# A change to a kernel

A Trainium2 kernel in raw Bass. Each change is traced through the code before it is run; then its result is given, and at the end why.

## The inputs

From the reference program:

~~~python
kernel_name = 'mk_seq_postln_d2_jaxref_r8_38eb13'
~~~

The reference program's inputs, by name, type and shape:

~~~text
L0_attn_hidden_states: float32 [4, 512, 512]
L0_attn_Wq: float32 [512, 512]
L0_attn_Wk: float32 [128, 512]
L0_attn_Wv: float32 [128, 512]
L0_attn_Wo: float32 [512, 512]
L0_ffn_qweight_gu: uint32 [64, 2752]
L0_ffn_qzeros_gu: uint32 [4, 344]
L0_ffn_scales_gu: float32 [4, 2752]
L0_ffn_g_idx_gu: int32 [512]
L0_ffn_qweight_down: uint32 [172, 512]
L0_ffn_qzeros_down: uint32 [10, 64]
L0_ffn_scales_down: float32 [10, 512]
L0_ffn_g_idx_down: int32 [1376]
L1_attn_wq: float32 [4096, 512]
L1_attn_wk: float32 [1024, 512]
L1_attn_wv: float32 [1024, 512]
L1_attn_wo: float32 [512, 4096]
L1_ffn_W_up: float32 [512, 512]
L1_ffn_gate_w: float32 [4, 512]
L1_ffn_expert_bias: float32 [4]
L1_ffn_lora_A: float32 [4, 8, 512]
L1_ffn_lora_B: float32 [4, 512, 8]
~~~

## The kernel

This version passes the check below. Parts that the changes do not touch are left out, as marked.

~~~python
import math
from contextlib import ExitStack
import concourse.bass as bass
from concourse import mybir
ALU = mybir.AluOpType
ACT = mybir.ActivationFunctionType
AX = mybir.AxisListType
F32 = mybir.dt.float32
F32R = mybir.dt.float32r
BF16 = mybir.dt.bfloat16
U32 = mybir.dt.uint32
I32 = mybir.dt.int32
P = 128
D = 512
KC = D // P
NB = 4
S = 512
TT = S // P
EPS = 1e-5
H0 = 32
G0 = 8
HD0 = D // H0
R0 = H0 // G0
KV0 = G0 * HD0
KEEP = 128
TOP = 8
NEG = -3.0e38
INTER = 1376
FT = (INTER + P - 1) // P
GU_GROUPS = 4
DN_GROUPS = 10
TARGET = 124.0
WITHIN = 3.5
PACK = 8
H1 = 32
G1 = 8
R1 = H1 // G1
HD1 = 128
WIN = 64
NW = S // WIN
W1 = (R1 + 2) * HD1
E1 = 4
RK = 8
START = 8
def rows_of(f):
    return min(P, INTER - f * P)
def after(k, unit=1):
    return unit * k + START
class Place:
    def __init__(self, nc, ctx, prefix):
        self.nc, self.ctx, self.prefix = nc, ctx, prefix
        self.owned = []
        ctx.callback(self.release)
    def release(self):
        if self.owned:
            self.nc.clear_and_free_semaphores(self.owned)
            self.nc.all_engine_barrier()
    def sbuf(self, name, shape, dtype=F32):
        return self.ctx.enter_context(self.nc.sbuf_tensor(self.prefix + name, shape, dtype))
    def psum(self, name, shape, dtype=F32):
        return self.ctx.enter_context(self.nc.psum_tensor(self.prefix + name, shape, dtype))
    def sem(self, name):
        s = self.nc.alloc_semaphore(self.prefix + name)
        self.owned.append(s)
        return s
    def sems(self, name, n=2):
        return [self.sem(f"{name}{i}") for i in range(n)]
def bcast(ap, axis, n):
    v = ap.unsqueeze(axis)
    shape = list(v.shape)
    shape[axis] = n
    return v.broadcast_to(shape)
def wait_apart(eng, sem, value, passed):
    eng.wait_ge(sem, value)
    eng.sem_inc(passed, 1)
def start_ahead(eng, *groups):
    for g in groups:
        for s in (g if isinstance(g, list) else [g]):
            eng.sem_inc(s, START)
def dequantise(nc, a, w_gu, w_dn, space):
    CH = 512
    with ExitStack() as ctx:
        m = Place(nc, ctx, "dq_")
        words = space.bitcast(U32)[:, 0:4 * INTER].rearrange("p (s n) -> p s n", s=2)
        shift = m.sbuf("shift", [P, 1], U32)
        iota = m.sbuf("iota", [16, 1])
        gidx_i = m.sbuf("gidx_i", [16, D + INTER], I32)
        gidx = m.sbuf("gidx", [16, D + INTER])
        wrap = m.sbuf("wrap", [16, D + INTER])
        onehot = m.sbuf("onehot", [16, D + INTER])
        scale_gu = m.sbuf("scale_gu", [GU_GROUPS, 2 * INTER])
        scale_dn = m.sbuf("scale_dn", [DN_GROUPS, D])
        zw_gu = m.sbuf("zw_gu", [GU_GROUPS, 2 * INTER // PACK], U32)
        zw_dn = m.sbuf("zw_dn", [DN_GROUPS, D // PACK], U32)
        zi_gu = m.sbuf("zi_gu", [GU_GROUPS, 2 * INTER], U32)
# ... lines 96 to 271 left out
            start_ahead(dve, rotated, low_done)
            dve.wait_ge(weights_in, 16 * (KC + 1))
            half = HD0 // 2
            def rotate(b, t):
                s, k2 = t % 2, b * 2 + t // 2
                dve.wait_ge(projected[s], after(k2 + 1))
                dve.wait_ge(summed[s], after(k2))
                for src, lo, heads, cos in ((ps_q[:, s, :], 0, H0, 0), (ps_kv[:, s, 0:KV0], D, G0, 2)):
                    width = heads * HD0
                    x = src.rearrange("p (h d) -> p h d", d=HD0)
                    c_out = cosed[:, s, lo:lo + width].rearrange("p (h d) -> p h d", d=HD0)
                    s_out = sined[:, s, lo:lo + width].rearrange("p (h d) -> p h d", d=HD0)
                    nc.vector.tensor_tensor(c_out, x, bcast(rope[:, t, cos, :], 1, heads), ALU.mult)
                    nc.vector.tensor_tensor(s_out[:, :, 0:half], x[:, :, half:],
                                            bcast(rope[:, t, cos + 1, 0:half], 1, heads), ALU.mult)
                    nc.vector.tensor_tensor(s_out[:, :, half:], x[:, :, 0:half],
                                            bcast(rope[:, t, cos + 1, half:], 1, heads), ALU.mult)
                last = nc.vector.tensor_copy(v_all[:, b, :, t, :], ps_kv[:, s, KV0:2 * KV0]
                                             .rearrange("p (g d) -> p g d", d=HD0))
                last.then_inc(rotated[s], 1)
            def low_parts(b, t):
                s, k2 = t % 2, b * 2 + t // 2
                dve.wait_ge(high_done[s], after(k2 + 1))
                (qr, kr), (qh, kh), (ql, kl) = roped_views(s), stack_views(s, 0), stack_views(s, 1)
                nc.vector.tensor_tensor(ql.bitcast(F32R), qr, qh, ALU.subtract)
                for i in range(2):
                    last = nc.vector.tensor_tensor(kl[i].bitcast(F32R), kr, kh[i], ALU.subtract)
                last.then_inc(low_done[s], 1)
            with dve.Fori(0, NB) as b:
                for t in range(TT + 1):
                    if t < TT:
                        rotate(b, t)
                    if t >= 1:
                        low_parts(b, t - 1)
        @block.gpsimd
        def _(pool):
            start_ahead(pool, summed)
            with pool.Fori(0, NB) as b:
                for t in range(TT):
                    s, k2 = t % 2, b * 2 + t // 2
                    pool.wait_ge(rotated[s], after(k2 + 1))
                    pool.wait_ge(low_done[s], after(k2))
                    nc.gpsimd.tensor_tensor(roped[:, s, :], cosed[:, s, :], sined[:, s, :], ALU.add)\
                        .then_inc(summed[s], 1)
        @block.scalar
        def _(act):
            start_ahead(act, high_done, evacuated, stored)
            def high_parts(b, t):
                s, k2 = t % 2, b * 2 + t // 2
                act.wait_ge(summed[s], after(k2 + 1))
                act.wait_ge(stack_used[s], after(k2))
                (qr, kr), (qh, kh) = roped_views(s), stack_views(s, 0)
                nc.scalar.activation(qh.bitcast(F32R), qr, ACT.Copy)
                for i in range(2):
                    last = nc.scalar.activation(kh[i].bitcast(F32R), kr, ACT.Copy)
                last.then_inc(high_done[s], 1)
            def evacuate(b, t):
                for g in range(GROUPS):
                    bank, c = group(b, t, g)
                    act.wait_ge(transposed[bank], c + 1)
                    act.wait_ge(stored[bank], after(c, 16))
                    nc.scalar.activation(turned[:, bank, :, :], ps_t[:, bank, :].rearrange("p (k c) -> p k c", c=P),
                                         ACT.Copy).then_inc(evacuated[bank], 1)
                    act.wait_ge(evacuated[bank], after(c + 1))
                    dram, x = (qT_dram, g * GROUP) if g < QB // GROUP else (kT_dram, 0)
                    dst = dram.rearrange("(b k p) (t c) -> b t p k c", b=NB, p=P, t=TT)
                    act.dma_start(dst[b, t][:, x:x + GROUP, :], turned[:, bank, :, :]).then_inc(stored[bank], 16)
            with act.Fori(0, NB) as b:
                for t in range(TT + 1):
                    if t < TT:
                        high_parts(b, t)
                    if t >= 1:
                        evacuate(b, t - 1)
            for s in range(2):
                act.wait_ge(stored[s], after(NB * TT * GROUPS // 2, 16))
def attend_layer0(nc, a, ident, ident16, v_all, qT_dram, kT_dram, o_all):
    PAIRS = NB * G0
    UNITS = 2 * TT
    TURNS = PAIRS // 2
    CHUNKS = TT * (TT + 1) // 2
# ... lines 352 to 358 stand in the diff
        kT = m.sbuf("kT", [P, 2, S], F32R)
        mask32 = m.sbuf("mask32", [P, P])
        mask = m.sbuf("mask", [P, P], BF16)
        exps = [m.sbuf(f"exps{u}", [P, R0, (u % TT + 1) * P]) for u in range(UNITS)]
        scores_sb = [m.sbuf(f"scores{u}", [P, R0, (u % TT + 1) * P]) if u % TT else None for u in range(UNITS)]
        junk = m.sbuf("junk", [P, 2, R0, S], BF16)
        junk_act = m.sbuf("junk_act", [P, 3, R0, S], BF16)
        guess = m.sbuf("guess", [P, TT, 2])
        half = m.sbuf("half", [P, R0])
        iota = m.sbuf("iota", [P, R0, TOP])
        nmax = m.sbuf("nmax", [P, SLOTS, R0])
        stats = m.sbuf("stats", [P, SLOTS, R0, 6])
        thr = m.sbuf("thr", [P, SLOTS, R0])
# ... lines 372 to 378 stand in the diff
        picked = m.sbuf("picked", [P, R0, 2, TOP])
        bound = m.sbuf("bound", [P, R0, 2])
        unsure = m.sbuf("unsure", [P, R0])
        unsure_sum = m.sbuf("unsure_sum", [P, 1])
        unsure_all = m.sbuf("unsure_all", [P, 1])
        unsure_int = m.sbuf("unsure_int", [P, 1], I32)
        rsum = m.sbuf("rsum", [P, SLOTS, R0])
        rinv = m.sbuf("rinv", [P, SLOTS, R0])
        pT = m.sbuf("pT", [P, 2, R0 * P])
        ps_s = m.psum("ps_s", [P, R0, S])
        ps_t = m.psum("ps_t", [P, 2, R0 * P])
        ps_o = m.psum("ps_o", [P, 2, 512])
        consts_in = m.sem("consts_in")
        consts_ready = m.sem("consts_ready")
        heads_in = m.sems("heads_in")
        scored = m.sem("scored")
        stated = m.sem("stated")
        copied = m.sem("copied")
        exped = m.sem("exped")
        moved = m.sems("moved", 5)
        counted = m.sems("counted", 4)
        step_done = m.sem("step_done")
        rated = m.sem("rated")
        chained = m.sem("chained")
        reduced = m.sem("reduced")
        flagged = m.sem("flagged")
        passed = m.sem("passed")
        pool_passed = m.sem("pool_passed")
        kept = m.sem("kept")
        turned = m.sems("turned")
        pT_out = m.sems("pT_out")
        attended = m.sems("attended")
        scaled = m.sem("scaled")
        block = ctx.enter_context(nc.Block())
        def chunk(ii, u, kb):
            local = (u // TT) * CHUNKS + (u % TT) * (u % TT + 1) // 2 + kb
            return local % 2, ii * CHUNKS + local // 2
        def searched(ii, u):
            return ii * SEARCHED + (u // TT) * (TT - 1) + u % TT - 1
        def turns(eng, step):
            def run(ii, u, last):
                def has(stage, ahead):
                    v = u + ahead
                    if v < 0 or (last and v >= UNITS):
                        return
                    if v >= UNITS:
                        stage(ii + 1, v - UNITS)
                    else:
                        stage(ii, v)
                step(has)
            for u in range(-AHEAD, 0):
                run(0, u, False)
            with eng.Fori(0, TURNS - 1) as ii:
                for u in range(UNITS):
                    run(ii, u, False)
            for u in range(UNITS):
                run(TURNS - 1, u, True)
        @block.sync
        def _(sp):
            for dst, src in ((mask32, "causal"), (guess, "guess"), (iota, "iota8")):
                sp.dma_start(dst[:], a[src]).then_inc(consts_in, 16)
            def load(i, s):
                for c in range(R0 // 2):
                    sp.dma_start(qT[:, s, c, :].bitcast(F32), qT_dram[bass.ds((i * 2 + c) * P, P), :]).then_inc(heads_in[s], 16)
                sp.dma_start(kT[:, s, :].bitcast(F32), kT_dram[bass.ds(i * P, P), :]).then_inc(heads_in[s], 16)
            load(0, 0)
            load(1, 1)
            with sp.Fori(1, TURNS) as ii:
                for s in range(2):
                    sp.wait_ge(scored, (ii - 1) * UNITS + (s + 1) * TT)
                    load(ii * 2 + s, s)
        @block.tensor
        def _(pe):
            start_ahead(pe, *attended)
            pe.wait_ge(consts_ready, 4)
            def scores(ii, u):
                s, qt = u // TT, u % TT
                n = ii * UNITS + u
                L = (qt + 1) * P
                if qt == 0:
                    pe.wait_ge(heads_in[s], 16 * (R0 // 2 + 1) * (ii + 1))
                pe.wait_ge(exped, after(n))
                for j in range(R0):
                    rows = slice(j % 2 * (P // 2), (j % 2 + 1) * (P // 2))
                    nc.tensor.matmul(ps_s[:, j, 0:L], qT[rows, s, j // 2, qt * P:(qt + 1) * P],
                                     kT[rows, s, 0:L], start=True, stop=False)
                for j in range(R0):
                    last = nc.tensor.matmul(ps_s[:, j, L - P:L], ident16[:], mask[:], start=False, stop=True)
                last.then_inc(scored, 1)
            def values(ii, u):
                s, slot, qt, i = u % 2, u % SLOTS, u % TT, ii * 2 + u // TT
                n = ii * UNITS + u
                probs = exps[u] if qt == 0 else scores_sb[u]
                pe.wait_ge(kept, n + 1)
                pe.wait_ge(scaled, after(n - 1))
                def attend(kb):
                    bank, c = chunk(ii, u, kb)
                    pe.wait_ge(pT_out[bank], after(c + 1))
                    for j in range(R0):
                        last = nc.tensor.matmul(ps_o[:, s, j * HD0:(j + 1) * HD0], pT[:, bank, j * P:(j + 1) * P],
                                                v_all[:, i, kb, :], start=(kb == 0 and j == 0),
                                                stop=(kb == qt), skip_group_check=True)
                    last.then_inc(attended[bank], 1)
                for kb in range(qt + 1):
                    bank, c = chunk(ii, u, kb)
                    pe.wait_ge(pT_out[bank], after(c))
                    for j in range(R0):
                        last = nc.tensor.transpose(ps_t[:, bank, j * P:(j + 1) * P],
                                                   probs[:, j, kb * P:(kb + 1) * P], ident[:])
                    last.then_inc(turned[bank], 1)
                    if kb >= 1:
# ... lines 490 to 496 stand in the diff
        def _(dve):
            def statistics(ii, u):
                slot, qt, n = u % SLOTS, u % TT, ii * UNITS + u
                dve.wait_ge(scored, n + 1)
                dve.wait_ge(scaled, after(n - AHEAD))
                last = nc.vector.tensor_reduce(nmax[:, slot, :], ps_s[:, :, 0:(qt + 1) * P], AX.X, ALU.max, negate=True)
                for j in range(R0 if qt >= 1 else 0):
                    last = nc.vector.bn_stats(stats[:, slot, j, :], ps_s[:, j, 0:qt * P])
                last.then_inc(stated, 1)
            def count_scores(ii, u, c):
                slot, L = u % SLOTS, (u % TT + 1) * P
                for j in range(R0):
                    last = nc.vector.tensor_scalar(junk[:, c // 4, j, 0:L], scores_sb[slot][:, j, 0:L], thr[:, slot, j:j + 1], None,
                                                   ALU.is_ge, ALU.add, accum_out=count[:, slot, c, j:j + 1])
                return last
            def first_count(ii, u):
                if u % TT == 0:
                    return
                k = searched(ii, u)
                dve.wait_ge(copied, k + 1)
                dve.wait_ge(moved[0], k + 1)
                count_scores(ii, u, 0).then_inc(counted[0], 1)
            def select(ii, u):
                slot, qt, n = u % SLOTS, u % TT, ii * UNITS + u
                L = (qt + 1) * P
                done = [0]
                def settle(last):
                    done[0] += 1
                    last.then_inc(step_done, 1)
                    dve.wait_ge(step_done, done[0])
                if qt == 0:
                    dve.wait_ge(exped, after(n + 1))
                    nc.vector.reciprocal(rinv[:, slot, :], rsum[:, slot, :]).then_inc(kept, 1)
                    return
                k = searched(ii, u)
                dve.sem_clear(step_done)
                wait_apart(dve, exped, after(n + 1), passed)
                dve.wait_ge(moved[4], k + 1)
                last = count_scores(ii, u, 4)
                settle(last)
                nc.vector.tensor_scalar(missing[:], count[:, slot, 4, :], -1.0, float(KEEP), ALU.mult, ALU.add)
                for j in range(R0):
                    row = scores_sb[slot][:, j, 0:L]
                    last = nc.vector.scalar_tensor_tensor(out=row, in0=row, scalar=thr[:, slot, j:j + 1],
                                                          in1=exps[slot][:, j, 0:L], op0=ALU.is_lt, op1=ALU.mult)
                settle(last)
                for j in range(R0):
                    nc.vector.max(top[:, j, 1:TOP + 1], scores_sb[slot][:, j, 0:L])
                last = nc.vector.tensor_tensor(hot[:], iota[:], bcast(missing[:], 2, TOP), ALU.is_equal)
                settle(last)
                for side in range(2):
                    last = nc.vector.tensor_tensor(picked[:, :, side, :], hot[:], top[:, :, side:side + TOP], ALU.mult)
                settle(last)
                settle(nc.vector.tensor_reduce(bound[:], picked[:], AX.X, ALU.add))
                nc.vector.scalar_tensor_tensor(out=unsure[:], in0=bound[:, :, 0], scalar=1.0, in1=bound[:, :, 1],
                                               op0=ALU.mult, op1=ALU.is_le,
                                               accum_out=unsure_sum[:]).then_inc(rated, 1)
                for j in range(R0):
                    row = exps[slot][:, j, 0:L]
                    last = nc.vector.scalar_tensor_tensor(out=scores_sb[slot][:, j, 0:L], in0=row,
                                                          scalar=bound[:, j, 1:2], in1=row, op0=ALU.is_gt,
                                                          op1=ALU.mult, accum_out=rsum[:, slot, j:j + 1])
                settle(last)
            def select_again(slot, L):
                rest = scores_sb[slot]
                done = 0
                dve.sem_clear(step_done)
                for r in range(ROUNDS):
                    if r >= 1:
                        dve.wait_ge(step_done, done)
                    src = exps[slot] if r == 0 else rest
                    for j in range(R0):
                        last = nc.vector.max(top[:, j, 1:TOP + 1], src[:, j, 0:L])
                    last.then_inc(step_done, 1)
                    dve.wait_ge(step_done, done + 1)
                    for j in range(R0):
                        last = nc.vector.match_replace(rest[:, j, 0:L], top[:, j, 1:TOP + 1],
                                                       src[:, j, 0:L], 0.0)
                    last.then_inc(step_done, 1)
                    done += 2
                dve.wait_ge(step_done, done)
                for j in range(R0):
                    last = nc.vector.scalar_tensor_tensor(
                        out=rest[:, j, 0:L], in0=exps[slot][:, j, 0:L], scalar=1.0, in1=rest[:, j, 0:L],
                        op0=ALU.mult, op1=ALU.subtract, accum_out=rsum[:, slot, j:j + 1])
                last.then_inc(step_done, 1)
                dve.wait_ge(step_done, done + 1)
            def finish(ii, u):
                slot, qt = u % SLOTS, u % TT
                if qt == 0:
                    return
                wait_apart(dve, flagged, searched(ii, u) + 1, passed)
                rows = dve.value_load(unsure_int[0:1, 0:1])
                with dve.If(rows > 0):
# ... lines 591 to 599 stand in the diff
        @block.gpsimd
        def _(pool):
            t = nc.gpsimd
            pool.wait_ge(consts_in, 48)
            t.tensor_copy(mask[:], mask32[:]).then_inc(consts_ready, 1)
            t.memset(half[:], 0.5).then_inc(consts_ready, 1)
            t.memset(top[:], 0.0).then_inc(consts_ready, 1)
            t.memset(tmp[:], 0.0).then_inc(consts_ready, 1)
            def chain():
                pool.sem_clear(chained)
                done = [0]
                def settle(last):
                    done[0] += 1
                    last.then_inc(chained, 1)
                    pool.wait_ge(chained, done[0])
                return settle
            def first_guess(ii, u):
                slot, qt = u % SLOTS, u % TT
                if qt == 0:
                    return
# ... lines 620 to 626 stand in the diff
                t.tensor_tensor(dev, dev, dev, ALU.mult)
                t.tensor_scalar(mean, mean, 0.5, 0.0, ALU.mult, ALU.add)
                settle(t.tensor_scalar(var, var, 4.0 / (qt * P), 0.0, ALU.mult, ALU.add))
                settle(t.tensor_tensor(var, var, dev, ALU.add))
                settle(t.tensor_tensor(sd, var, half[:], ALU.pow))
                t.tensor_scalar(slope[:, slot, :], sd, guess[:, qt, 1:2], None, ALU.mult)
                settle(t.tensor_scalar(sd, sd, guess[:, qt, 0:1], None, ALU.mult))
                t.tensor_tensor(thr[:, slot, :], sd, mean, ALU.add).then_inc(moved[0], 1)
            def move(c):
                def stage(ii, u):
                    slot, qt = u % SLOTS, u % TT
                    if qt == 0:
                        return
                    k = searched(ii, u)
                    L = (qt + 1) * P
# ... lines 642 to 648 stand in the diff
                        settle(t.tensor_tensor(by, new, rate, ALU.mult))
                    else:
                        settle(t.tensor_scalar(new, count[:, slot, c, :], -0.5, L / 2 - TARGET, ALU.mult, ALU.add))
                        t.tensor_tensor(by, new, rate, ALU.mult)
                        t.tensor_tensor(outside, new, new, ALU.mult)
                        settle(t.tensor_tensor(turn, new, old, ALU.mult))
                        t.tensor_scalar(outside, outside, WITHIN * WITHIN, 1.0, ALU.is_gt, ALU.mult)
                        settle(t.tensor_scalar(turn, turn, 0.0, -0.5, ALU.is_lt, ALU.mult))
                        settle(t.tensor_tensor(by, by, outside, ALU.mult))
                        t.tensor_tensor(more, by, turn, ALU.mult)
                        settle(t.tensor_tensor(turn, rate, turn, ALU.mult))
                        t.tensor_tensor(rate, rate, turn, ALU.add)
                        settle(t.tensor_tensor(by, by, more, ALU.add))
                    t.tensor_tensor(thr[:, slot, :], thr[:, slot, :], by, ALU.add).then_inc(moved[c + 1], 1)
                return stage
            def flag(ii, u):
                if u % TT == 0:
                    return
                k = searched(ii, u)
                wait_apart(pool, rated, k + 1, pool_passed)
                t.partition_all_reduce(unsure_all[:], unsure_sum[:], P, bass.bass_isa.ReduceOp.add)\
                    .then_inc(reduced, 1)
# ... lines 671 to 682 stand in the diff
            start_ahead(act, exped, pT_out, scaled)
            def exponentials(ii, u):
                slot, qt, n = u % SLOTS, u % TT, ii * UNITS + u
                L = (qt + 1) * P
                act.wait_ge(stated, n + 1)
                if qt >= 1:
                    nc.scalar.activation(scores_sb[slot][:, :, 0:L], ps_s[:, :, 0:L], ACT.Copy).then_inc(copied, 1)
                for j in range(R0):
                    sums = {"accum_out": rsum[:, slot, j:j + 1]} if qt == 0 else {}
                    last = nc.scalar.activation(exps[slot][:, j, 0:L], ps_s[:, j, 0:L], ACT.Exp,
                                                bias=nmax[:, slot, j:j + 1], **sums)
                last.then_inc(exped, 1)
            def count_scores(c):
                def stage(ii, u):
                    slot, qt = u % SLOTS, u % TT
                    if qt == 0:
                        return
                    L = (qt + 1) * P
                    act.wait_ge(moved[c], searched(ii, u) + 1)
                    for j in range(R0):
                        last = nc.scalar.activation(junk_act[:, c - 1, j, 0:L], scores_sb[slot][:, j, 0:L], ACT.Sign,
                                                    bias=thr[:, slot, j:j + 1], scale=-1.0,
# ... lines 705 to 716 stand in the diff
                act.wait_ge(attended[bank], after(c + 1))
                act.wait_ge(kept, ii * UNITS + u + 1)
                for j in range(R0):
                    last = nc.scalar.activation(o_all[:, i, qt, j * HD0:(j + 1) * HD0],
                                                ps_o[:, s, j * HD0:(j + 1) * HD0], ACT.Copy,
# ... lines 722 to 732 stand in the diff
    def __init__(self, m):
        self.res = m.sbuf("res", [P, 2, D])
        self.xn = m.sbuf("xn", [P, 2, D])
        self.stats = m.sbuf("stats", [P, 2, 6])
        self.mv = m.sbuf("mv", [P, 2, 2])
        self.sd = m.sbuf("sd", [P, 2, 1])
        self.rstd = m.sbuf("rstd", [P, 2, 1])
        self.summed = m.sems("n_summed")
        self.stated = m.sems("n_stated")
        self.meaned = m.sems("n_meaned")
        self.rooted = m.sems("n_rooted")
        self.inverted = m.sems("n_inverted")
        self.normed = m.sems("n_normed")
        self.passed = m.sem("n_passed")
        self.pool_passed = m.sem("n_pool_passed")
    def on_dve(self, nc, dve, s, k2, out=None):
        out = self.xn[:, s, :] if out is None else out
        dve.wait_ge(self.summed[s], after(k2 + 1))
        nc.vector.bn_stats(self.stats[:, s, :], self.res[:, s, :]).then_inc(self.stated[s], 1)
        wait_apart(dve, self.stated[s], k2 + 1, self.passed)
        nc.vector.bn_aggr(self.mv[:, s, :], self.stats[:, s, :]).then_inc(self.meaned[s], 1)
        dve.wait_ge(self.rooted[s], k2 + 1)
        nc.vector.reciprocal(self.rstd[:, s, :], self.sd[:, s, :]).then_inc(self.inverted[s], 1)
        dve.wait_ge(self.inverted[s], k2 + 1)
        nc.vector.tensor_scalar(out, self.res[:, s, :], self.mv[:, s, 0:1], self.rstd[:, s, :],
                                ALU.subtract, ALU.mult).then_inc(self.normed[s], 1)
    def on_act(self, nc, act, s, k2, eps):
        act.wait_ge(self.meaned[s], k2 + 1)
        nc.scalar.activation(self.sd[:, s, :], self.mv[:, s, 1:2], ACT.Sqrt, bias=eps[:, 0:1])\
            .then_inc(self.rooted[s], 1)
def project_out0(nc, a, ident, eps, x_all, xT_all):
    with ExitStack() as ctx:
        m = Place(nc, ctx, "o0_")
        w = m.sbuf("w", [P, KC, D])
        rows = m.sbuf("rows", [P, TT, D])
        rowsT = m.sbuf("rowsT", [P, 2, D])
        x = m.sbuf("x", [P, 2, D])
        norm = Norm(m)
        ps_t = m.psum("ps_t", [P, 2, D])
        ps_y = m.psum("ps_y", [P, 2, D])
        ps_n = m.psum("ps_n", [P, 2, D])
        w_in = m.sem("w_in")
        x_in = m.sems("x_in")
        gathered = m.sem("gathered")
        batch_turned = m.sem("batch_turned")
        turned = m.sems("turned")
        rowsT_out = m.sems("rowsT_out")
        projected = m.sems("projected")
        copied = m.sems("copied")
        xn_turned = m.sems("xn_turned")
        xT_out = m.sems("xT_out")
        block = ctx.enter_context(nc.Block())
        o_view = x_all[:].rearrange("p b (g t c) -> p b t g c", g=G0, t=TT)
        x_view = x_all[:].rearrange("p b (t c) -> p b t c", t=TT)
        @block.sync
        def _(sp):
            sp.dma_start(w[:], a["wo0T"].rearrange("(k p) n -> p k n", p=P)).then_inc(w_in, 16)
            src = a["x"].rearrange("(b t p) n -> b t p n", b=NB, t=TT)
            with sp.Fori(0, NB) as b:
                for t in range(TT):
                    s, k2 = t % 2, b * 2 + t // 2
                    sp.wait_ge(norm.summed[s], after(k2))
                    sp.dma_start(x[:, s, :], src[b, t]).then_inc(x_in[s], 16)
        @block.gpsimd
        def _(pool):
            start_ahead(pool, copied)
            with pool.Fori(0, NB) as b:
                wait_apart(pool, batch_turned, after(b), norm.pool_passed)
                for t in range(TT):
                    nc.gpsimd.tensor_copy(rows[:, t, :].rearrange("p (g c) -> p g c", g=G0),
                                          o_view[:, b, t, :, :]).then_inc(gathered, 1)
                pool.wait_ge(gathered, b * TT + TT)
                for t in range(TT):
                    s, k2 = t % 2, b * 2 + t // 2
                    wait_apart(pool, norm.normed[s], after(k2 + 1), norm.pool_passed)
                    nc.gpsimd.tensor_copy(x_view[:, b, t, :], norm.xn[:, s, :]).then_inc(copied[s], 1)
        @block.tensor
        def _(pe):
            start_ahead(pe, batch_turned, turned, projected, xn_turned)
            pe.wait_ge(w_in, 16)
# ... lines 813 to 867 left out
        last = nc.tensor.transpose(ps[:, s, k * P:(k + 1) * P], norm.xn[:, s, k * P:(k + 1) * P], ident[:])
    last.then_inc(turned[s], 1)
def feed_forward0(nc, a, ident, eps, x_all, xT_all, w_gu, w_dn):
    USES = [(FT + 1 - f) // 2 for f in range(2)]
    with ExitStack() as ctx:
        m = Place(nc, ctx, "f0_")
        hT = m.sbuf("hT", [P, FT, S])
        silu = m.sbuf("silu", [P, 2, S])
        norm = Norm(m)
        ps_g = m.psum("ps_g", [P, 2, S])
        ps_u = m.psum("ps_u", [P, 2, S])
# ... lines 879 to 954 left out
def attend_layer1(nc, a, ident, ident16, x_all, xT_all):
    HP = R1 // 2
    PADS = S + WIN
    with ExitStack() as ctx:
# ... lines 959 to 968 left out
        oT = m.sbuf("oT", [P, R1, S])
# ... lines 970 to 1019 left out
        def _(pe):
            pe.wait_ge(padded, 3)
            def body(gg, g, b, i):
# ... lines 1023 to 1028 left out
                def scores(hp):
# ... lines 1030 to 1063 left out
                scores(0)
# ... lines 1065 to 1071 left out
                scores(1)
# ... lines 1073 to 1313 left out
def program(nc, a, out, debug=None):
    qT_dram = nc.dram_tensor("qT_scratch", [NB * H0 // 2 * P, S], F32).ap()
    kT_dram = nc.dram_tensor("kT_scratch", [NB * G0 * P, S], F32).ap()
    with ExitStack() as ctx:
# ... lines 1318 to 1322 left out
        xT_all = m.sbuf("xT_all", [P, KC, NB, S])
# ... lines 1324 to 1356 left out
def constants():
    import numpy as np
    inv_freq = (1.0 / np.float32(10000.0) ** (np.arange(0, HD0, 2, dtype=np.float32) / np.float32(HD0)))
    freqs = np.outer(np.arange(S, dtype=np.float32), inv_freq.astype(np.float32)).astype(np.float32)
# ... lines 1361 to 1372 left out
    for row in range(P, S):
# ... lines 1374 to 1390 left out
def layout(i):
    import numpy as np
    x = i["L0_attn_hidden_states"].reshape(NB * S, D)
# ... lines 1394 to 1415 left out
def kernel(**inputs):
# ... lines 1417 to 1426 left out
    out = nc.dram_tensor("out", [NB * S, D], F32, kind="ExternalOutput").ap()
    debug = nc.dram_tensor("debug", [3, NB * S, D], F32, kind="ExternalOutput").ap() if DEBUG else None
    program(nc, aps, out, debug)
    r = run_bass_kernel_spmd(nc, [arrays], core_ids=[0])
    return r.results[0]["out"].reshape(NB, S, D)
DEBUG = False
~~~

## The check

Each version is built for the chip and then run in the instruction-level simulator with its race detector on. The run must end, and the outputs must be finite and agree with the reference within bounds. A version can fail by a data race, a semaphore race, a deadlock, NaN or inf, wrong values, a read of memory that it has not written, or a refusal by the build. The simulator fills memory that was never written with NaN and refuses most reads of bytes that still belong to an earlier tile. The race detector takes semaphore waits and drains, with what follows from them, as order. Queue order serves between TensorE's matmuls and transposes, except in the row-tile case below; on another engine it does not order a compute instruction's write after an earlier compute instruction's read, whatever the distance. It also counts as data races, when nothing orders them, two engines on one PSUM bank and 32-partition quadrant, reads included; two matmuls from different row tiles of one tiling mode into one bank and quadrant; and two Pool instructions in which different Q7 cores both read or both write the same 16 partitions, the cores being counted from each operand's start partition. A wait on an engine's compute instruction covers its earlier compute instructions. Most reads of SBUF or PSUM bytes last written under another tensor's name are refused, padding included.

## Change 1, to the kernel above

~~~diff
--- before.py
+++ after.py
@@ -352,7 +352,7 @@
     ROUNDS = KEEP // TOP
     SEARCHED = 2 * (TT - 1)
     SLOTS = UNITS
-    AHEAD = 4
+    AHEAD = 6
     with ExitStack() as ctx:
         m = Place(nc, ctx, "a0_")
         qT = m.sbuf("qT", [P, 2, R0 // 2, S], F32R)
@@ -372,7 +372,7 @@
         slope = m.sbuf("slope", [P, SLOTS, R0])
         count = m.sbuf("count", [P, SLOTS, 5, R0])
         error = m.sbuf("error", [P, SLOTS, 2, R0])
-        tmp = m.sbuf("tmp", [P, 5, 4, R0])
+        tmp = m.sbuf("tmp", [P, SLOTS, 5, 4, R0])
         missing = m.sbuf("missing", [P, R0])
         top = m.sbuf("top", [P, R0, TOP + 1])
         hot = m.sbuf("hot", [P, R0, TOP])
@@ -490,7 +490,7 @@
                         attend(kb - 1)
                 attend(qt)
             def step(has):
-                has(scores, 4)
+                has(scores, 6)
                 has(values, 0)
             turns(pe, step)
         @block.vector
@@ -591,9 +591,9 @@
                     select_again(slot, (qt + 1) * P)
                 nc.vector.reciprocal(rinv[:, slot, :], rsum[:, slot, :]).then_inc(kept, 1)
             def step(has):
-                has(statistics, 4)
+                has(statistics, 6)
                 has(select, 1)
-                has(first_count, 4)
+                has(first_count, 5)
                 has(finish, 1)
             dve.wait_ge(consts_ready, 4)
             turns(dve, step)
@@ -620,7 +620,7 @@
                 wait_apart(pool, stated, ii * UNITS + u + 1, pool_passed)
                 st = stats[:, slot, :, :]
                 settle = chain()
-                var, dev, mean, sd = (tmp[:, 0, x, :] for x in range(4))
+                var, dev, mean, sd = (tmp[:, slot, 0, x, :] for x in range(4))
                 t.tensor_tensor(dev, st[:, :, 1], st[:, :, 4], ALU.subtract)
                 t.tensor_tensor(var, st[:, :, 2], st[:, :, 5], ALU.add)
                 settle(t.tensor_tensor(mean, st[:, :, 1], st[:, :, 4], ALU.add))
@@ -642,7 +642,7 @@
                     wait_apart(pool, counted[c], k + 1, pool_passed)
                     new, old = error[:, slot, c % 2, :], error[:, slot, (c + 1) % 2, :]
                     settle = chain()
-                    by, turn, more, outside = (tmp[:, c + 1, x, :] for x in range(4))
+                    by, turn, more, outside = (tmp[:, slot, c + 1, x, :] for x in range(4))
                     rate = slope[:, slot, :]
                     if c == 0:
                         settle(t.tensor_scalar(new, count[:, slot, c, :], 1.0, -TARGET, ALU.mult, ALU.add))
@@ -671,12 +671,12 @@
                 wait_apart(pool, reduced, k + 1, pool_passed)
                 t.tensor_copy(unsure_int[:], unsure_all[:]).then_inc(flagged, 1)
             def step(has):
-                has(first_guess, 4)
-                has(move(1), 3)
                 has(move(3), 2)
+                has(first_guess, 6)
                 has(move(2), 3)
                 has(flag, 1)
-                has(move(0), 4)
+                has(move(1), 4)
+                has(move(0), 5)
             turns(pool, step)
         @block.scalar
         def _(act):
@@ -705,12 +705,15 @@
                                                     accum_out=count[:, slot, c, j:j + 1])
                     last.then_inc(counted[c], 1)
                 return stage
-            def probs_out(ii, u):
-                for kb in range(u % TT + 1):
+            def probs_out(kb):
+                def stage(ii, u):
+                    if kb > u % TT:
+                        return
                     bank, c = chunk(ii, u, kb)
                     act.wait_ge(turned[bank], c + 1)
                     act.wait_ge(attended[bank], after(c))
                     nc.scalar.activation(pT[:, bank, :], ps_t[:, bank, :], ACT.Copy).then_inc(pT_out[bank], 1)
+                return stage
             def output(ii, u):
                 s, slot, qt, i = u % 2, u % SLOTS, u % TT, ii * 2 + u // TT
                 bank, c = chunk(ii, u, qt)
@@ -722,11 +725,14 @@
                                                 scale=rinv[:, slot, j:j + 1])
                 last.then_inc(scaled, 1)
             def step(has):
-                has(count_scores(1), 3)
                 has(count_scores(3), 2)
-                has(probs_out, 0)
+                has(probs_out(0), 0)
                 has(count_scores(2), 3)
-                has(exponentials, 4)
+                has(probs_out(1), 0)
+                has(count_scores(1), 4)
+                has(probs_out(2), 0)
+                has(exponentials, 6)
+                has(probs_out(3), 0)
                 has(output, 0)
             turns(act, step)
 class Norm:
~~~

### Trace

1. The hunks, in order.
 - `AHEAD = 6` alters the prologue length and the `scaled` wait in `statistics`.
 - `tmp` becomes `[P, SLOTS, 5, 4, R0]`, 320 to 2560 bytes a partition.
 - PE: `scores` ahead 4 to 6; touches `ps_s`, `qT`, `kT`, `scored`.
 - DVE: `statistics` 6, `first_count` 5; touches `stats`, `nmax`, `junk`.
 - Pool: `first_guess` and `move` index `tmp` by slot; the stage order is now move3(2), first_guess(6), move2(3), flag(1), move1(4), move0(5).
 - ACT: `probs_out` is split by `kb` and interleaved; `count_scores(1)` 4, `exponentials` 6.

2. Space. `tmp` grows by 2240 bytes. Most of the enclosing tensors are in left-out lines, so no total can be formed. `t.memset(tmp[:], 0.0)` still writes the whole tensor, and every operand stays SBUF on Pool with unit steps.

3. Prologue arithmetic. `range(-6, 0)` gives u = -6..-1, and `has` skips v < 0. Unit 0 meets `scores`, `statistics`, `first_guess` and `exponentials` at step -6, `first_count` and `move(0)` at -5, `move(1)` at -4, `move(2)` at -3, `move(3)` at -2, `select` at -1, `values` at 0. Each stage of each unit is met once. In the last turn u = 2 gives v = 8 for ahead 6, and `last` returns. In a middle turn u = 2 gives `stage(ii + 1, 0)`.

4. Semaphore floor. `dve.wait_ge(scaled, after(n - AHEAD))` is n + 2 against a start of 8: for n = 0 it is 2, for n = 6 it is 8, for n = 7 it is 9, so the output of unit 0 is required. No value is negative.

5. Is there a cycle? At step u, unit w reaches `select` at step w-1, needing moved[4] from Pool step w-2, counted[3] from ACT step w-2, moved[3] from Pool step w-3, counted[2] from ACT step w-3, moved[2] and counted[1] at w-4, moved[1] and counted[0] at w-5, copied and moved[0] at w-6. Each hop goes to an earlier step or to an earlier place in the step. `statistics(u+6)` needs the output of u-1, on ACT a step earlier. `finish(u+1)` waits for `flag`, which stands behind `move(2)` of u+3; that needs ACT's count2, behind `probs_out(0)` of u, which needs `values(u)`, whose `kept` came from DVE step u-1. The chain ends.

6. The split `probs_out`. PE transposes kb, then attends kb-1, and waits `pT_out[bank]` at `after(c)`. ACT puts count2, count1 and `exponentials(u+6)` between kb 0 and 3. `exponentials` needs `stated` from `statistics(u+6)`, first in DVE step u, and `scored`, before `values(u)` on PE. Neither needs a later kb. `output` remains last, so bank and count order are as before.

7. Slot reuse. SLOTS = 8. `exponentials(n)` on ACT step n-6 overwrites `exps` and `scores_sb` of unit n-8. `output(n-8)` at ACT step n-8 had waited for `attended` and `kept`, covering PE's transposes and DVE's reads. `stats` and `nmax` are guarded by `scaled` through n-7. For `qT`/`kT`, `load` waits for `scored` past the old half, and `scores` waits for all 48 of each load. This closes.

8. `tmp`, why slots? `statistics(n+1)` now precedes `first_count(n)`, so `stated` no longer covers `first_guess(n)`'s last read of `sd` and `mean`. With slots the next writer is unit n+8, whose `stated` follows `scaled` and so the whole of unit n. `move(0)` gains in the same way. Indices 0 and c+1 = 1..4 keep stages apart within a slot.

9. `junk_act` on ACT: does `count_scores(1)` of n write over that of n-1 unordered? It waits for moved[1](n), which Pool raises at step n-5 after `move(1)` of n-1, which waited for counted[1]. Likewise `move(1)(n)` follows `move(2)(n-1)`, and `move(2)(n)` follows `move(3)(n-1)`. The new Pool order closes all three.

10. `junk[:, 0]` on DVE: `first_count(n)` waits for copied(n) and moved[0](n), which go back to `statistics(n)`, now ahead of `first_count(n-1)`. In steady state `select(n-4)` runs before it in the same step, has the same qt >= 1, and its `settle` waits on a later DVE increment. So that case closes.

11. The prologue lacks that `select`: `first_count(1)`, (2), (3) run at steps -4, -3, -2 and rewrite `junk[:, 0, j, 0:256]`. At -3 the waits are scored(3), copied(2) and moved[0](2), all reaching only to `statistics(2)`, ahead of `first_count(1)`. This is a write after a write on DVE with no semaphore between. Nobody reads `junk`, and same-j writes stand several DVE instructions apart (the other rows plus `statistics(3)`). The Trainium skill's Vector page states strict FIFO and a pipeline flush after each operation, and warns only of reads after writes; the check names a write after an earlier read. The point stays open as a risk, with no wrong value possible.

12. Remaining Pool state: `sem_clear(chained)` follows a settled wait in each stage. `error[:, slot, c % 2]` is rewritten two moves later, after the settled `turn` product. `slope` is rewritten before a settle that covers it. `unsure_sum`, `unsure_all` and `unsure_int` keep their order, since `select`, `flag` and `finish` all keep ahead 1.

13. PSUM: `ps_s` holds 4 banks, one unit. `scores(n)` waits for `exped` of n-1, which follows `stated` of n-1; `exponentials(n)` waits for `stated(n)`. No two engines share a bank unordered. `ps_o` still waits for `scaled` at `after(n - 1)`, and `ps_t` for `pT_out`.

14. Weighing. No cycle, stale value or bank conflict was found. The riskiest new access with a reader is Pool's reuse of `tmp`, closed by `tmp[:, slot, 0, x, :]` with `scaled`. The one open point is the dead `junk` overwrite in the prologue, a race only if ordered writes of one engine count. The forecast is a pass, with a data race as the alternative.

Verdict before the run: it passes the check (chance of passing: 66 in 100).

### Result

The version failed with a data race.

~~~text
RaceCondition: Single-core race (core 0)
WRITE(a0_junk) without proper synchronization with prior op WRITE(a0_junk) which is DVE instruction #174, but this WRITE is only synchronized with DVE instructions through #173.
Prior Instruction I-1528 : DVE TensorScalarPtr wait:S[a0_moved0]>=1 out=[dt.bfloat16@a0_junk_set:[[4096, 128], [1, 256]], dt.float32@a0_count_set+20:[[160, 128], [1, 1]]] in=[dt.float32@a0_scores1_set:[[1024, 128], [1, 256]], dt.float32@a0_thr_set+4:[[32, 128], [1, 1]]] op0=AluOpType.is_ge reverse0=False op1=AluOpType.add reverse1=False apply_transpose=False is_tensor_scalar_addr=False is_scalar_tensor_tensor=False is_tensor_tensor_scan=False negate_second_output=False 
Current Instruction I-1541 : DVE TensorScalarPtr wait:S[a0_moved0]>=2 out=[dt.bfloat16@a0_junk_set:[[4096, 128], [1, 384]], dt.float32@a0_count_set+40:[[160, 128], [1, 1]]] in=[dt.float32@a0_scores2_set:[[1536, 128], [1, 384]], dt.float32@a0_thr_set+8:[[32, 128], [1, 1]]] op0=AluOpType.is_ge reverse0=False op1=AluOpType.add reverse1=False apply_transpose=False is_tensor_scalar_addr=False is_scalar_tensor_tensor=False is_tensor_tensor_scan=False negate_second_output=False 
  Fi
~~~

## Trying a fix

Step 11 found this fault. I-1528 is `first_count(1)` (`moved0` at 1, 256 columns), and I-1541 is `first_count(2)` (`moved0` at 2, 384 columns), both writing `junk[:, 0]`. A repair can supply a wait covering each `first_count` before the next.

~~~diff
--- before.py
+++ after.py
@@ -517,4 +517,5 @@
                 dve.wait_ge(moved[0], k + 1)
                 count_scores(ii, u, 0).then_inc(counted[0], 1)
+                dve.wait_ge(counted[0], k + 1)
             def select(ii, u):
                 slot, qt, n = u % SLOTS, u % TT, ii * UNITS + u
~~~

The added wait needs only the increment DVE has just issued, so it adds no cycle. It puts every `first_count` write before any later DVE write, prologue included. No space is added, and the values start at 1. The remaining risk is another unordered pair from the deeper lookahead that the first message hid; the recounted `junk_act`, `tmp` and slot reuse all close, so a pass is likely. Chance of passing: 85 in 100.

The patched version passed the check.

The pass confirms that the prologue pair was the fault, and no second fault showed; the patched version was not run on a chip. The patch supplies the missing wait and keeps the deeper lookahead, but over-orders. It also waits in steady state, where step 10 found cover, and holds every next DVE instruction until the `first_count` is complete. No line reads `junk`, so the added wait changes no result and serves the check alone. A wait for `counted[0]` at `k`, before the next count, could do.

## Why change 1 failed

The deciding rule is the check's: outside TensorE, only waits and drains, with what follows from them, give order, and the message applies it to two writes of one engine.

Before the change, `has(statistics, 4)` stood beside `has(first_count, 4)`. `statistics(n)` therefore followed `first_count(n-1)`, and the waits of `first_count(n)` reached past it.

On a chip (not run) nothing is harmed: no printed line reads `junk`, and `accum_out` goes to separate slots. Only the checker objects.

The trace in hindsight. Step 11 found the exact pair and then weighed it away. It said "This is a write after a write on DVE with no semaphore between", yet step 14 made it "a race only if ordered writes of one engine count". It assumed that the strict FIFO (which the skill's TensorE and PSUM pages state, not the Vector page that step 11 names), the flush of the Vector page, or the check's phrase on a write after an earlier read, could excuse a write after a write. The flush is not a drain instruction, and the Vector page calls it no data-visibility fence. Neither the several instructions between the two writes nor the lack of a reader excused them here.

Step 5's "earlier place in the step" is loose across engines, since each has its own order. Step 2's "unit steps" holds for the `tmp` views, but `st[:, :, 1]` in `first_guess` steps six elements; nothing rests on it. The other recounted numbers (320 to 2560 bytes, `scaled` 8 for n = 6, 48 per load) hold.

To carry over. When a change moves pipeline stages apart, recheck, in the prologue as well as in steady state, each scratch output that successive units rewrite on one engine other than TensorE: this check needs a wait or a drain that reaches the earlier write, directly or through what follows from it, even if nobody reads the output.
